# A change to a kernel

A Trainium2 kernel in raw Bass. Each change is traced through the code before it is run; then its result is given, and at the end why.

## The inputs

The reference program's inputs, by name, type and shape:

~~~text
x: float32 [32, 112, 256]
ctx_1024: float32 [32, 375, 256]
mask_BxS2_bk1: bool [32, 375]
L0_attn_q_a: float32 [16, 256, 64]
L0_attn_q_b: float32 [16, 64, 16]
L0_attn_k_a: float32 [16, 256, 64]
L0_attn_k_b: float32 [16, 64, 16]
L0_attn_v_w: float32 [256, 256]
L0_attn_v_b: float32 [256]
L0_attn_o_w: float32 [256, 256]
L0_attn_o_b: float32 [256]
L0_xattn_Wq: float32 [256, 512]
L0_xattn_Wkv: float32 [256, 1024]
L0_xattn_Wo: float32 [512, 256]
L0_xattn_ln_x_g: float32 [256]
L0_xattn_ln_x_b: float32 [256]
L0_xattn_ln_l_g: float32 [256]
L0_xattn_ln_l_b: float32 [256]
L0_xattn_ln_o_g: float32 [256]
L0_xattn_ln_o_b: float32 [256]
L0_ffn_router_w: float32 [256, 8]
L0_ffn_router_b: float32 [8]
L0_ffn_W1: float32 [8, 256, 128]
L0_ffn_b1: float32 [8, 128]
L0_ffn_W2: float32 [8, 128, 256]
L0_ffn_b2: float32 [8, 256]
L1_attn_W_DQ: float32 [256, 64]
L1_attn_W_UQ: float32 [64, 256]
L1_attn_W_QR: float32 [64, 128]
L1_attn_W_DKV: float32 [256, 64]
L1_attn_W_UK: float32 [64, 256]
L1_attn_W_UV: float32 [64, 256]
L1_attn_W_KR: float32 [256, 8]
L1_attn_W_O: float32 [256, 256]
L1_xattn_Wq: float32 [256, 256]
L1_xattn_Wk: float32 [256, 256]
L1_xattn_Wv: float32 [256, 256]
L1_xattn_Wo: float32 [256, 256]
L1_xattn_bo: float32 [256]
L1_ffn_wq: float32 [256, 256]
L1_ffn_wk: float32 [256, 256]
L1_ffn_wv: float32 [256, 256]
L1_ffn_wp: float32 [256, 256]
L1_ffn_wo: float32 [256, 256]
L1_ffn_ln1_g: float32 [256]
L1_ffn_ln1_b: float32 [256]
L1_ffn_ln2_g: float32 [256]
L1_ffn_ln2_b: float32 [256]
L1_ffn_sel_w: float32 [256, 32]
L1_ffn_keys: float32 [32, 256, 128]
L1_ffn_values: float32 [32, 128, 256]
~~~

## The kernel

This version passes the check below. Parts that the changes do not touch are left out, as marked.

~~~python
from contextlib import ExitStack
import numpy as np
import concourse.bass as bass
from concourse import mybir
F32 = mybir.dt.float32
U8 = mybir.dt.uint8
ACT = mybir.ActivationFunctionType
ALU = mybir.AluOpType
AX_X = mybir.AxisListType.X
P = 128
T = 112
D = 256
DC = D // P
H = 16
HD = D // H
SLOT = 32
HS = P // SLOT
HG = H // HS
S2 = 375
CC = 3
CK = S2 // CC
KQ = S2 + T
XH, XD = 8, 64
# ... lines 24 to 27 left out
RPW = RP + 1
EPS = 1e-5
BIG = 1.5e38
CONST = {}
# ... lines 32 to 41 left out
TOKENS = 32 * T
TILES = TOKENS * K1 // P + E1 - 1
PADDED = TILES + 1
REGION = TOKENS
FAR = 1e7
PART = {}
for _name, _width in (("earlier", T), ("upto", E1), ("slot0", E1), ("reply", 4 * K1), ("step", TOKENS // P), ("tile", PADDED), ("limit", TILES)):
# ... lines 49 to 59 left out
def constants():
    c = np.zeros((P, ALL_W), np.float32)
    def put(name, a):
        at, width = (CONST if name in CONST else PART if name in PART else PART0)[name]
# ... lines 64 to 70 left out
    put("keep0", np.tile(np.where(causal, BIG, -BIG), (1, HS)))
    put("keep1T", np.tile(np.where(causal.T, 80.0, -1e30), (1, HS)))
    inv = (1.0 / np.float32(10000.0) ** (np.arange(0, HD, 2, dtype=np.float32) / np.float32(HD))).astype(np.float32)
    at = np.concatenate([np.arange(S2), np.arange(T)]).astype(np.float32)
    ang = (at[:, None] * inv[None, :]).astype(np.float32)
    put("cosX", np.tile(np.cos(ang).T, (P // 8, 1)))
    put("sinX", np.concatenate([np.tile(-np.sin(ang).T, (8, 1)), np.tile(np.sin(ang).T, (8, 1))]))
# ... lines 78 to 99 left out
    put("slot0", np.tile(np.arange(E1) * REGION + 1, (P, 1)))
    put("reply", np.arange(T)[:, None] * K1 + (np.arange(4)[:, None] * T * K1 + np.arange(K1)[None, :]).reshape(1, -1))
    put("step", np.tile(np.arange(TOKENS // P) * P, (P, 1)))
    put("tile", np.tile(np.arange(PADDED), (P, 1)))
# ... lines 104 to 106 left out
    put("slot00", np.tile(np.arange(E0) * REGION + 1, (P, 1)))
    put("reply0", np.arange(T)[:, None] * K0 + (np.arange(4)[:, None] * T * K0 + np.arange(K0)[None, :]).reshape(1, -1))
    put("step0", np.tile(np.arange(TOKENS // P) * P, (P, 1)))
    put("tile0", np.tile(np.arange(PADDED0), (P, 1)))
# ... lines 111 to 118 left out
    def __init__(self, eng, sem, once=None):
        self.eng, self.sem, self.once = eng, sem, once
# ... lines 121 to 127 left out
    def enter(self, first=1):
        self.loop, self.first, self.per = self.n, first, self.k
# ... lines 130 to 160 left out
def at_least(eng, sem, n):
    if not isinstance(n, int) or n > 0:
        eng.wait_ge(sem, n)
class Ring:
# ... lines 165 to 168 left out
    def count(self, c, e):
# ... lines 170 to 189 left out
    def take(self, eng, c, e):
        eng.wait_ge(self.full[c % self.size], self.count(c, e) + 1)
# ... lines 192 to 194 left out
    def emptied(self, eng, c, e):
        eng.wait_ge(self.free[c % self.size], self.count(c, e) + 1)
def decoder(nc, t):
    NB = t["x"].shape[0]
    whole = ExitStack()
    with whole:
        def allocators(stack, tag):
            def sb(name, shape, dt=F32):
                return stack.enter_context(nc.sbuf_tensor(f"{tag}_{name}", shape, dt))
            def psum(name, shape=(P, 512)):
                return stack.enter_context(nc.psum_tensor(f"{tag}_{name}", list(shape), F32))
# ... lines 206 to 214 left out
            return sb, psum, sem
        sb, _, _ = allocators(whole, "g")
        X = sb("residual", [P, NB, D])
        C = sb("constants", [P, CONST_W])
        half = sb("minus_half", [P, 4])
        def const(name, parts=P):
            at, width = CONST[name]
            return C[0:parts, at:at + width]
        G = dict(NB=NB, X=X, constants=C, const=const, half=half, alloc=allocators, t=t)
        with ExitStack() as layer1:
            sb, _, sem = allocators(layer1, "d1")
            G["empty"], G["emptied"] = sb("empty", [P, D + 2]), sem("emptied")
            G["slots"] = nc.dram_tensor("expert_slots", [E1 * REGION + P, D + 2], F32).ap()
            G["replies"] = nc.dram_tensor("expert_replies", [TOKENS * K1 + P * TILES, D], F32).ap()
            G["slots0"] = nc.dram_tensor("first_slots", [E0 * REGION + P, D + 2], F32).ap()
            G["replies0"] = nc.dram_tensor("first_replies", [TOKENS * K0 + P * TILES0, D], F32).ap()
# ... lines 231 to 241 left out
            with ExitStack() as both:
                sb, _, sem = allocators(both, "c1")
                G["contexts"], G["context_loaded"] = [sb(f"context{i}", [P, CC, D]) for i in range(3)], sem("context_loaded")
# ... lines 245 to 252 left out
def load_layer0(nc, G, stack, background):
    t, NB = G["t"], G["NB"]
    sb, _, sem = G["alloc"](stack, "w0")
# ... lines 256 to 274 left out
    with ExitStack() as own:
        sbt, psum, sem = G["alloc"](own, "p0")
        low = {n: (sbt(f"{n}a", [P, H // 2, D]), sbt(f"{n}b", [P, H // 2, 2 * HD])) for n in ("q", "k")}
        bank = [psum(f"bank{i}") for i in range(4)]
# ... lines 279 to 340 left out
        self.age = {name: self.NORMALISE if name in normalise or name in self.BANKLESS else
                    self.FINISH + (name in late) if name in ("spread", "project") else self.PREPARE for name in names}
# ... lines 343 to 349 left out
def frames(eng, NB, body, chain=None, ahead=AHEAD, behind=BEHIND, turns=2, unroll=None):
# ... lines 351 to 368 left out
def attention(nc, G, stack, cfg):
    NB, const = G["NB"], G["const"]
    plan = cfg.plan
    U = plan.units
    sb, psum, sem = G["alloc"](stack, cfg.tag)
    scores = [psum("scores0"), psum("scores1")]
    flipped = [psum("flipped0"), psum("flipped1")]
    heads_out = cfg.heads_out = [psum("heads_out0"), psum("heads_out1")]
    ring = cfg.ring = Ring([psum("ring0"), psum("ring1")], [sem("ring_full0"), sem("ring_full1")],
# ... lines 378 to 389 left out
    cfg.inverse_rows, cfg.normed = sb("inverse_rows", [P, 4 * T]), sb("normed", [P, 4 * T])
    scored, scores_free, maxed, tops_ready = sem("scored"), sem("scores_free"), sem("maxed"), sem("tops_ready")
    exped, turned, copied, valued = sem("exped"), sem("turned"), sem("copied"), sem("valued")
# ... lines 393 to 395 left out
    cfg.normed_ready = sem("normed_ready")
    cfg.scores_free, cfg.valued, cfg.wide_ready = scores_free, valued, wide_ready
# ... lines 398 to 404 left out
    def pieces(part, e, par, s, *more, skip=None):
        for name in plan.steps.get(s, ()):
            age = plan.age[name]
# ... lines 408 to 425 left out
    def _(pe):
        cfg.pe_start(pe)
        def body(e, par):
            for s in range(U):
                if unit(e, s, 0):
                    b, u, n = unit(e, s, 0)
                    at_least(pe, scores_free if cfg.bounds else exped, n - 1)
                    cfg.pe_scores(pe, b, u, par, scores[u % 2]).then_inc(scored, 1)
                if unit(e, s, 2):
                    b, u, n = unit(e, s, 2)
                    pe.wait_ge(exped, n + 1)
# ... lines 437 to 440 left out
                    ins.then_inc(turned, 1)
# ... lines 442 to 456 left out
    def _(act):
        cfg.act_start(act)
        def body(e, par):
            for s in range(U):
                if unit(e, s, 2):
                    b, u, n = unit(e, s, 2)
                    act.wait_ge(turned, n + 1)
# ... lines 464 to 466 left out
                if unit(e, s, cfg.exp_lag):
# ... lines 468 to 479 left out
                    ins.then_inc(exped, 1)
# ... lines 481 to 489 left out
    def _(dve):
        chain = Chain(dve, dve_chain, once=dve_once)
        cfg.dve_start(dve, chain)
        def body(e, par):
            for s in range(U):
                if unit(e, s, 0):
# ... lines 496 to 503 left out
                    nc.vector.tensor_reduce(top[0:T, u % 2, :], hold if cfg.bounds else bank, AX_X,
                                            ALU.max).then_inc(maxed, 1)
                    dve.wait_ge(maxed, n + 1)
# ... lines 507 to 510 left out
                if s == 1 and not missing(e - 3):
                    b = e - 3
                    dve.wait_ge(exped, (b + 1) * U)
# ... lines 514 to 516 left out
class Flow:
    def __init__(self, banks, steps, bankless=("stats", "scale", "scores", "bound", "exp"), ahead=AHEAD, behind=BEHIND, turns=2, unroll=None):
        self.banks, self.names, self.bankless = banks, [name for name, _ in steps], bankless
        self.ahead, self.behind, self.turns, self.unroll = ahead, behind, turns, unroll
        self.age = dict(steps)
        self.order = [name for name in self.names if name not in bankless]
        self.n = len(self.order)
    def spot_of(self, name, b):
        return self.order.index(name), b + self.age[name]
class Timetable(Flow):
    def __init__(self, banks, steps, bankless, NB, turns, behind, grouped, until):
        super().__init__(banks, steps, bankless, ahead=NB, behind=behind, turns=turns)
        self.grouped, self.until, self.NB = grouped, until, NB
        self.spots = {}
        for e in range(NB + behind):
            for name in self.order:
                if self.due(name, e - self.age[name]):
                    self.spots[name, e - self.age[name]] = len(self.spots)
        self.n = -(-len(self.spots) // banks) * banks
    def due(self, name, b):
        if name in self.grouped and b % 4 != 3:
            return False
        return 0 <= b < self.until.get(name, self.NB)
    def spot_of(self, name, b):
        return self.spots[name, b], 0
# ... lines 542 to 548 stand in the diff
    cfg.psum = psum
    cfg.allocate(sb, sem)
    block = stack.enter_context(nc.Block())
    def missing(b):
        return isinstance(b, int) and not 0 <= b < NB
    def pieces(part, e, par, skip=None):
        for name in plan.names:
            age = plan.age[name]
            if isinstance(plan, Timetable):
                if plan.due(name, e - age):
                    part(name, e - age, (par - age) % plan.turns, plan.spots.get((name, e - age)), 0)
                continue
            c = None if name in plan.bankless else plan.order.index(name)
            if not missing(e - age):
                part(name, e - age, (par - age) % plan.turns, c, e)
# ... lines 564 to 590 left out
class Norm:
    def __init__(self, sb, sem, tag):
        self.stats, self.mv = sb(f"stats{tag}", [P, 6]), sb(f"mv{tag}", [P, 2])
        self.var, self.rstd = sb(f"var{tag}", [P, 1]), sb(f"rstd{tag}", [P, 1])
        self.var_ready, self.rstd_ready = sem(f"var_ready{tag}"), sem(f"rstd_ready{tag}")
class Phase:
    pairs = False
    bounds = True
# ... lines 599 to 604 stand in the diff
        self.NB = G["NB"]
    def sync(self, sp):
        pass
    def pool_start(self, pool, chain):
        pass
    def dve_start(self, dve, chain):
# ... lines 611 to 615 left out
    def allocate_norm(self, sb, sem, tag=""):
# ... lines 617 to 624 left out
        self.nc.gpsimd.tensor_tensor(n.rstd[0:T, :], n.var[0:T, :], self.G["half"][0:T, 0:1],
                                     ALU.pow).then_inc(n.rstd_ready, 1)
# ... lines 627 to 631 left out
        bank = ring.claim(pe, c, e)
# ... lines 633 to 668 left out
    def ready_all(self, eng, names, b, claimed=None):
        last = {}
        if isinstance(self.plan, Timetable):
            for c, name in sorted((self.plan.spots[name, b], name) for name in names):
                last[c % self.ring.size] = (c, name)
            for _, name in last.values():
                self.ready(eng, name, b, claimed)
            return
        for name in names:
            c, age = self.plan.order.index(name), self.plan.age[name]
            bank = c % self.ring.size
            if claimed is None or claimed % self.ring.size != bank:
                if bank not in last or (age, c) > last[bank][0]:
                    last[bank] = ((age, c), name)
        for _, name in last.values():
            self.ready(eng, name, b)
# ... lines 685 to 693 left out
        bank = self.ring.claim(pe, c, body)
# ... lines 695 to 700 left out
        bank = self.ring.claim(pe, c, body)
# ... lines 702 to 709 left out
        bank = self.ring.claim(pe, c, body)
# ... lines 711 to 715 left out
        bank = self.ring.take(act, c, body)
        self.ring.freed(self.nc.scalar.activation(dst, src_of(bank), ACT.Copy), c)
class FirstDispatch:
# ... lines 719 to 721 left out
    PE = ("gT0", "gT1", "route", "rank")
    ACT = ("gT0", "gT1", "route", "gcopy")
    DVE = ("gstats", "gnorm", "gscale", "route", "choose1", "choose2", "choose3", "tag")
# ... lines 725 to 728 left out
        Q, E, K, NB = self.Q, E0, K0, G["NB"]
        self.slot_of = sb("slot_of", [P, NB, K], mybir.dt.int32)
        flat = {n: W1[n][:].rearrange("p c n -> p (c n)") for n in ("rq", "rk", "rv", "ro")}
        self.xT = [flat["rq"][:, 0:Q * T], flat["rk"][:, 0:Q * T]]
# ... lines 733 to 740 left out
        self.stats = flat["ro"][:, 288:312].rearrange("p (q s) -> p q s", q=Q)
# ... lines 742 to 745 left out
    def part(self, name, parts=P):
        at, width = PART0[name]
# ... lines 748 to 758 left out
    def sync(self, sp):
        at = CONST["keep0"][0]
        sp.dma_start(self.G["constants"][:, at:at + ALL_W - TABLE_W], self.G["t"]["constants"][:, TABLE_W:ALL_W]).then_inc(self.loaded, 16)
# ... lines 762 to 780 left out
            gp.tensor_tensor(self.rstd[0:T, :], self.var[0:T, :], self.G["half"][0:T, 0:self.Q], ALU.pow).then_inc(self.rstd_ready, 1)
# ... lines 782 to 795 left out
        bank = ring.claim(pe, c, 0)
# ... lines 797 to 819 left out
    def act(self, act, name, b, c):
# ... lines 821 to 824 left out
        elif name == "route":
            act.wait_ge(self.logits_ready, g + 1)
            score = self.score[0:T, :, :]
            nc.scalar.activation(score, score, ACT.Exp).then_inc(self.score_ready, 1)
# ... lines 829 to 832 left out
    def dve(self, dve, name, b, c, chain):
        nc, ring, phase, Q, E, K = self.nc, self.phase.ring, self.phase, self.Q, E0, K0
        X, g = self.G["X"], b // Q
# ... lines 836 to 839 left out
        if name == "gstats":
            nc.vector.bn_stats(self.stats[0:T, b % Q, :], X[0:T, b, :]).then_inc(self.measured, 1)
# ... lines 842 to 914 left out
class LatentAttention(Phase):
    tag = "x0"
    scale = XD ** -0.5 * XD ** -0.5
# ... lines 918 to 920 left out
        self.plan = Timetable(4, [("s0", 2), ("s1", 2), ("heads0", 3), ("k0", 1), ("k1", 1), ("s2", 2), ("heads1", 3),
                                  ("q0", 1), ("f0", 2), ("gs0", 10), ("n0", 2), ("n1", 2), ("v0", 1), ("f1", 2), ("f2", 2),
                                  ("s3", 2), ("f3", 2), ("k2", 1), ("n2", 2), ("v1", 1), ("v2", 1), ("f4", 2), ("gscale", 4),
                                  ("n3", 2), ("stats", 0), ("f5", 2), ("rank", 6), ("gT0", 4), ("gs1", 10), ("gT1", 4),
                                  ("again", 0), ("k3", 1), ("project", 3), ("route", 5), ("v3", 1), ("f6", 2), ("choose2", 6),
                                  ("q1", 1), ("scale", 0), ("finish", 3), ("ctx0", 0), ("f7", 2), ("ctx1", 0), ("gstats", 3),
# ... lines 927 to 932 left out
    def allocate(self, sb, sem):
# ... lines 934 to 957 left out
        self.exped, self.inverse_ready, self.weighted = sem("exped"), sem("inverse_ready"), sem("weighted")
        self.normed_ready, self.power_ready = sem("normed_ready"), sem("power_ready")
        self.dispatch.allocate(self, sb, sem)
    def sync(self, sp):
        self.dispatch.sync(sp)
        def used(before):
            sp.wait_ge(self.ctx_ready, before + 1)
            sp.wait_ge(self.mask_used, before + 1)
# ... lines 966 to 977 left out
            self.nc.gpsimd.tensor_tensor(self.crstd[0:CK, :], self.cvar[0:CK, :], self.G["half"][0:CK, 0:CC],
                                         ALU.pow).then_inc(self.crstd_ready, 1)
# ... lines 980 to 995 left out
    def pe(self, pe, name, b, par, c, body):
# ... lines 997 to 1036 left out
        elif name in ("s0", "s1", "s2", "s3"):
# ... lines 1038 to 1042 left out
            for i in range(2):
                half = slice(XD * i, XD * (i + 1))
                at = 512 * (2 * (m % 2) + i)
# ... lines 1046 to 1132 left out
    def dve(self, dve, name, b, par, c, body, chain):
        nc, ring, X = self.nc, self.ring, self.X
# ... lines 1135 to 1191 left out
        elif name == "finish":
            project, at = self.plan.spot_of("project", b)
# ... lines 1194 to 1204 left out
    def load(b, par, before=None):
# ... lines 1206 to 1224 left out
class Streamed(Phase):
# ... lines 1226 to 1230 left out
    def pe_heads(self, pe, b, par, c, body):
        bank = self.ring.claim(pe, c, body)
        pe.wait_ge(self.exped, b + 1)
# ... lines 1234 to 1238 left out
    def pe_probs(self, pe, name, b, c, body):
        j = int(name[1])
        bank = self.ring.claim(pe, c, body)
        pe.wait_ge(self.exped, b + 1)
# ... lines 1243 to 1247 left out
        bank = self.ring.claim(pe, c, body)
# ... lines 1249 to 1262 left out
        bank = self.ring.claim(pe, c, body)
# ... lines 1264 to 1269 left out
        bank = self.ring.claim(pe, c, body)
# ... lines 1271 to 1277 left out
        bank = self.ring.claim(pe, c, body)
# ... lines 1279 to 1291 left out
        bank = ring.take(dve, c, body)
# ... lines 1293 to 1298 left out
        bank = self.ring.take(dve, c, body)
        self.ring.freed(self.nc.vector.tensor_tensor(self.X[0:T, b, :], bank[0:T, 0:D], self.X[0:T, b, :], ALU.add), c)
class CausalAttention(Streamed):
    tag = "a0"
    scale = HD ** -0.5
    def __init__(self, nc, G, W):
        super().__init__(nc, G, W)
        self.plan = Flow(4, [("stats", 0), ("scores", 2), ("f0", 3), ("k", 1), ("bound", 2), ("f1", 3), ("f2", 3), ("scale", 0),
                             ("top", 2), ("f3", 3), ("bias", 0), ("less", 2), ("onT", 4), ("q", 1), ("heads", 3), ("xT", 0),
                             ("v", 1), ("exp", 2), ("back", 3), ("project", 4)],
                         bankless=("stats", "scale", "bias", "scores", "bound", "top", "less", "exp"))
    def allocate(self, sb, sem):
# ... lines 1311 to 1313 left out
        self.xT = [sb(f"xT{i}", [P, DC, T]) for i in range(2)]
# ... lines 1315 to 1322 left out
        self.lessened, self.exped = sem("lessened"), sem("exped")
    def sync(self, sp):
# ... lines 1325 to 1331 left out
        slots, empty = self.G["slots0"], self.G["empty"]
# ... lines 1333 to 1335 left out
        sp.dma_start(slots[E0 * REGION:E0 * REGION + P, :], empty[:, :]).then_inc(self.G["emptied0"], 16)
# ... lines 1337 to 1345 left out
    def pe(self, pe, name, b, par, c, body):
# ... lines 1347 to 1353 left out
        elif name == "scores":
            self.ready_all(pe, ("q", "k"), b)
            at_least(pe, self.bounded, b)
            for f in range(DC):
                for p in range(2):
                    for j in range(HS):
                        rows = slice(SLOT * j, SLOT * (j + 1))
                        at = 512 * j + (2 * f + p) * T
# ... lines 1362 to 1376 left out
    def act(self, act, name, b, par, c, body):
# ... lines 1378 to 1380 left out
        elif name == "q":
            bank = ring.take(act, c, body)
            for p in range(2):
                ins = nc.scalar.activation(self.q[par][:, p, :, :].rearrange("p f t -> p (f t)"), bank[:, 0:DC * T], ACT.Copy,
                                           scale=self.const("parity")[:, p:p + 1])
# ... lines 1386 to 1393 left out
        elif name == "exp":
            act.wait_ge(self.lessened, b + 1)
            self.reuse(act, "f3", b)
            nc.scalar.activation(self.probs[0:T, :, :], self.held[0:T, :, :], ACT.Exp, scale=self.scale).then_inc(self.exped, 1)
# ... lines 1398 to 1410 left out
    def dve(self, dve, name, b, par, c, body, chain):
        nc, ring, X = self.nc, self.ring, self.X
# ... lines 1413 to 1424 left out
        elif name == "bound":
            dve.wait_ge(self.scored, b + 1)
            at_least(dve, self.exped, b)
            nc.vector.scalar_tensor_tensor(
                self.held[0:T, :, :].rearrange("t (j i) k -> t j (i k)", j=HS),
                self.scores[0:T, :].rearrange("t (j c) -> t j c", c=512)[:, :, 0:4 * T], -BIG,
                bc(self.const("keep0", T), 1, HS), ALU.max, ALU.min).then_inc(self.bounded, 1)
# ... lines 1432 to 1443 left out
class RotaryAttention(Streamed):
    tag = "a1"
    scale = 24 ** -0.5
    def __init__(self, nc, G, W):
        super().__init__(nc, G, W)
        self.plan = Flow(4, [("stats", 0), ("scores", 2), ("turnk", 1), ("onT", 4), ("scale", 0), ("q", 1), ("heads", 3),
                             ("bound", 2), ("kc", 1), ("xT", 0), ("turnq", 1), ("v", 1), ("c", 0), ("kr", 0), ("exp", 2),
                             ("project", 4), ("back", 3)])
    def allocate(self, sb, sem):
        self.norm = self.allocate_norm(sb, sem)
        self.allocate_end(sb, sem)
        self.xn, self.xT = sb("xn", [P, D]), sb("xT", [P, DC, T])
# ... lines 1456 to 1464 left out
        self.set_up, self.scored, self.clipped_ready, self.exped = sem("set_up"), sem("scored"), sem("clipped_ready"), sem("exped")
    def sync(self, sp):
# ... lines 1467 to 1469 left out
        for b, context in enumerate(self.G["contexts"]):
            at_least(sp, self.G["context_loaded"], 16 * b)
            sp.dma_start(context[0:CK, :, :], self.G["t"]["ctx_1024"][b].rearrange("(c p) d -> p c d", p=CK)).then_inc(
# ... lines 1473 to 1481 left out
    def pe(self, pe, name, b, par, c, body):
        nc, ring, W = self.nc, self.ring, self.W
        if name == "scores":
# ... lines 1485 to 1487 left out
            for g in range(HG):
                for a in range(HS):
                    slot = slice(SLOT * a, SLOT * (a + 1))
# ... lines 1491 to 1533 left out
    def act(self, act, name, b, par, c, body):
# ... lines 1535 to 1547 left out
        elif name == "exp":
            act.wait_ge(self.clipped_ready, b + 1)
            self.nc.scalar.activation(self.probsT[par][0:T, :, :], self.clipped[0:T, :, :], ACT.Exp,
                                      scale=self.scale).then_inc(self.exped, 1)
# ... lines 1552 to 1555 left out
    def dve(self, dve, name, b, par, c, body, chain):
        nc, ring, X, const = self.nc, self.ring, self.X, self.const
# ... lines 1558 to 1565 left out
        elif name == "bound":
            dve.wait_ge(self.scored, b + 1)
            at_least(dve, self.exped, b)
            nc.vector.scalar_tensor_tensor(self.clipped[0:T, :, :],
                                           self.scores[0:T, :].rearrange("t (a c) -> t a c", c=512)[:, :, 0:HG * T], -80.0,
                                           bc(const("keep1T", T), 1, HS), ALU.max, ALU.min).then_inc(self.clipped_ready, 1)
# ... lines 1572 to 1585 left out
        elif name == "kc":
            bank = ring.take(dve, c, body)
            ring.freed(nc.vector.tensor_tensor(self.k[par][:], bank[:, 0:HG * T].rearrange("p (g t) -> p g t", g=HG),
                                               bc(self.kr_turned[:, :], 1, HG), ALU.add), c)
        elif name == "back":
            self.dve_back(dve, b, c, body, chain)
        elif name == "project":
            self.dve_project(dve, b, c, body)
# ... lines 1594 to 1608 stand in the diff
        N = self.plan.turns
        self.ctx = self.G["contexts"]
        self.ctxT = [sb(f"ctxT{i}", [P, DC, S2]) for i in range(N)]
        self.xn, self.xT = sb("xn", [P, D]), sb("xT", [P, DC, T])
        self.kq_raw, self.kq_swapped = sb("kq_raw", [P, DC, KQ]), sb("kq_swapped", [P, DC, KQ])
        self.kq_part, self.kq = sb("kq_part", [P, DC, KQ]), sb("kq", [P, DC, KQ])
        self.slots = [sb(f"slots{i}", [P, HG, KQ]) for i in range(N)]
        self.v = [sb(f"v{i}", [P, CC, H, SLOT]) for i in range(N)]
        self.top, self.top_wide = sb("top", [P, HG, HS]), sb("top_wide", [P, HG, P])
        self.q = sb("q", [P, HG, T])
        self.probsT = sb("probsT", [P, CC, HS, HG * T])
        self.ctx_loaded, self.swapped, self.slotted = self.G["context_loaded"], sem("swapped"), sem("slotted")
        self.xn_ready, self.x_biased, self.turned, self.set_up = sem("xn_ready"), sem("x_biased"), sem("turned"), sem("set_up")
        self.wide_ready = sem("wide_ready")
        self.scored, self.maxed = [sem(f"scored{i}") for i in range(2)], [sem(f"maxed{i}") for i in range(2)]
        self.flipped_ready, self.exped = sem("flipped_ready"), sem("exped")
        self.place_ready = sem("place_ready")
    def sync(self, sp):
        NB, ctx = self.NB, self.G["t"]["ctx_1024"]
        def load(b, par):
            sp.dma_start(self.ctx[par][0:CK, :, :],
                         ctx[b].rearrange("(c p) d -> p c d", p=CK)).then_inc(self.ctx_loaded, 16)
# ... lines 1631 to 1649 left out
    def place_half(self, eng, half, par):
        for r in range(2):
            for a in range(HS):
                src = 64 * half + 8 * (HS * r + a)
                dst = SLOT * a + 8 * half
                eng.dma_start(self.slots[par][dst:dst + 8, r::2, :], self.kq[src:src + 8, :, :]).then_inc(self.slotted, 16)
    def set_up_tiles(self, i):
        gp = self.nc.gpsimd
        gp.tensor_copy(self.slots[i][:, :, 0:S2], bc(bc(self.const("row16"), 1, HG)[:, :, 0], 2, S2)).then_inc(self.set_up, 1)
        gp.memset(self.slots[i][:, :, S2:KQ], 0.0).then_inc(self.set_up, 1)
# ... lines 1660 to 1662 left out
    def tiles_set_up(self, eng, b):
        if isinstance(b, int) and b < self.plan.turns:
            eng.wait_ge(self.set_up, 3 * (b + 1) + 1)
    def pool(self, pool, name, b, par, chain):
        if name == "stats":
            self.norm_power(pool, self.norm, b)
            if isinstance(b, int) and 1 <= b <= self.plan.turns:
                self.set_up_tiles(b - 1)
        elif name == "rope":
            pool.wait_ge(self.turned, b + 1)
            self.tiles_set_up(pool, b)
            if not isinstance(b, int) or b > 2:
                pool.wait_ge(self.flipped_ready, CC * (b - 2))
            pool.sem_inc(self.place_ready, 1)
    def pe(self, pe, name, b, par, c, body):
        nc, ring, W = self.nc, self.ring, self.W
# ... lines 1679 to 1691 stand in the diff
            bank = ring.claim(pe, c, body)
            pe.wait_ge(self.wide_ready, b + 1)
            for g in range(HG):
                ins = nc.tensor.transpose(bank[:, g * T:(g + 1) * T], self.top_wide[0:T, g, :],
                                          self.const("ident", T)[:, 0:T])
            ring.filled(ins, c)
        elif name[0:2] == "tr":
            i = int(name[2])
            if i == 0:
                self.ready(pe, "put", b)
            self.bank_free(pe, name, b)
# ... lines 1703 to 1709 stand in the diff
            f = int(name[3])
            bank = ring.claim(pe, c, body)
            if f == 0:
                pe.wait_ge(self.ctx_loaded, 16 * (b + 1))
            for i in range(CC):
                ins = nc.tensor.transpose(bank[:, i * CK:(i + 1) * CK], self.ctx[par][0:CK, i, f * P:(f + 1) * P],
                                          self.const("ident", CK)[:, 0:CK])
# ... lines 1717 to 1721 left out
        elif name in ("k0", "k1"):
# ... lines 1723 to 1733 left out
        elif name in ("headsA", "headsB"):
            bank = ring.claim(pe, c, body)
            pe.wait_ge(self.exped, (b + 1) * CC)
            if name == "headsA":
                self.ready_all(pe, ("v0", "v1", "v2"), b, c)
            first = 0 if name == "headsA" else 2
# ... lines 1740 to 1747 left out
        elif name in ("back0", "back1"):
            bank = ring.claim(pe, c, body)
            first = 2 * int(name[4])
# ... lines 1751 to 1755 left out
        elif name == "onT":
            bank = ring.claim(pe, c, body)
            self.ready_all(pe, ("back0", "back1"), b, c)
# ... lines 1759 to 1763 left out
        elif name == "project":
            self.pe_project(pe, b, c, body, W["co"])
    def act(self, act, name, b, par, c, body):
        if name in ("ctx0", "ctx1"):
            self.copy_out(act, c, body, self.ctxT[par][:, int(name[3]), :], lambda bank: bank[:, 0:S2])
        elif name == "xT":
            self.copy_out(act, c, body, self.xT[:].rearrange("p f t -> p (f t)"), lambda bank: bank[:, 0:DC * T])
# ... lines 1771 to 1785 stand in the diff
                          lambda bank: bank[0:CK, 0:D].rearrange("t (h d) -> t h d", h=H))
        elif name[0:2] == "tr":
            i = int(name[2])
# ... lines 1789 to 1796 stand in the diff
            self.reuse(act, "back1" if first else "back0", b)
# ... lines 1798 to 1814 stand in the diff
            self.norm_stats(self.norm, X[0:T, b, :], chain)
        elif name == "scale":
            self.reuse(dve, "xT", b)
            self.norm_scale(dve, self.norm, b, self.xn[0:T, :], X[0:T, b, :]).then_inc(self.xn_ready, 1)
            nc.vector.tensor_tensor(X[0:T, b, :], X[0:T, b, :], self.W["cb"][0:T, :], ALU.add).then_inc(self.x_biased, 1)
# ... lines 1820 to 1829 stand in the diff
                self.reuse(dve, "put", b)
                wide = self.top_wide[0:T, :, :].rearrange("t g (a s) -> t g a s", s=SLOT)[:, :, :, HD]
                nc.vector.tensor_scalar(wide, self.top[0:T, :, :], -1.0, None, ALU.mult).then_inc(self.wide_ready, 1)
        elif name == "rope":
            self.ready_all(dve, ("q", "k0", "k1"), b)
            nc.vector.tensor_tensor(self.kq_part[:], self.kq_raw[:], bc(const("cosX"), 1, DC), ALU.mult)
            dve.wait_ge(self.swapped, 32 * (b + 1))
            at_least(dve, self.slotted, 256 * b)
            chain.link(nc.vector.tensor_tensor(self.kq[:], self.kq_swapped[:], bc(const("sinX"), 1, DC), ALU.mult))
            nc.vector.tensor_tensor(self.kq[:], self.kq[:], self.kq_part[:], ALU.add).then_inc(self.turned, 1)
        elif name == "put":
            bank = ring.take(dve, c, body)
            at_least(dve, self.flipped_ready, b * CC)
            ring.freed(nc.vector.tensor_tensor(self.q[:], bank[:, 0:HG * T].rearrange("p (g t) -> p g t", g=HG),
# ... lines 1844 to 1857 left out
class Dispatch:
# ... lines 1859 to 1861 left out
    PE = ("gT0", "gT1", "route", "rank")
    ACT = ("gT0", "gT1", "route", "gcopy")
    DVE = ("gstats", "gnorm", "gscale", "choose1", "choose2", "choose3", "tag")
# ... lines 1865 to 1880 left out
        self.xT = [W1[n][:, 0:Q * T] for n in ("aq", "akc")]
# ... lines 1882 to 1885 left out
    def part(self, name, parts=P):
        at, width = PART[name]
# ... lines 1888 to 1893 left out
        self.stats, self.mv = sb("gstats", [P, Q, 6]), sb("gmv", [P, Q, 2])
# ... lines 1895 to 1922 left out
            gp.tensor_tensor(self.rstd[0:T, :], self.var[0:T, :], self.G["half"][0:T, 0:self.Q], ALU.pow).then_inc(self.rstd_ready, 1)
# ... lines 1924 to 1937 left out
        bank = ring.claim(pe, c, 0)
# ... lines 1939 to 1956 left out
            nc.tensor.matmul(bank[0:T, 0:Q * E], self.part("earlier", T), self.more[g % 2][0:T, :, :].rearrange("t q e -> t (q e)"),
                             start=True, stop=False)
# ... lines 1959 to 1961 left out
    def act(self, act, name, b, c):
        nc, ring, Q = self.nc, self.phase.ring, self.Q
        g = b // Q
        if name in ("gT0", "gT1"):
# ... lines 1966 to 1969 left out
            ring.freed(nc.scalar.activation(self.xT[f], bank[:, 0:Q * T], ACT.Identity, bias=self.ln[:, 1, f:f + 1],
                                            scale=self.ln[:, 0, f:f + 1]), c)
# ... lines 1972 to 1980 left out
    def dve(self, dve, name, b, c, chain):
# ... lines 1982 to 1987 left out
        if name == "gstats":
            phase.ready(dve, "project", b)
            nc.vector.bn_stats(self.stats[0:T, b % Q, :], S[0:T, b, :]).then_inc(self.measured, 1)
# ... lines 1991 to 2052 left out
class RelativeAttention(Streamed):
    tag = "r1"
    scale = HD ** -0.5
# ... lines 2056 to 2069 left out
    def allocate(self, sb, sem):
# ... lines 2071 to 2091 left out
        self.topped, self.lessened, self.exped = sem("topped"), sem("lessened"), sem("exped")
# ... lines 2093 to 2143 left out
    def pe(self, pe, name, b, par, c, body):
# ... lines 2145 to 2151 left out
        elif name == "scores":
            self.ready(pe, "k", b)
            pe.wait_ge(self.positioned[1], b + 2 if not isinstance(b, int) else min(b + 2, self.NB))
            at_least(pe, self.added, b)
            for f in range(DC):
                for p in range(2):
                    for j in range(HS):
                        rows = slice(SLOT * j, SLOT * (j + 1))
                        at = 512 * j + (2 * f + p) * T
# ... lines 2161 to 2163 left out
        elif name in ("pos0", "pos1"):
# ... lines 2165 to 2171 left out
            for p in range(2):
                for j in range(HS):
                    rows = slice(SLOT * j, SLOT * (j + 1))
                    at = 512 * j + p * RPW
# ... lines 2176 to 2266 left out
def layer1_weights(nc, G, stack):
# ... lines 2268 to 2274 left out
    R = 64
# ... lines 2276 to 2281 left out
    slots = [(heads(W["aq"], 0, R)[:, :, 0:HD], t["L1_attn_W_UQ"].rearrange("r (h d) -> r h d", h=H)),
# ... lines 2283 to 2286 left out
    for name, source in (("cq", "x_qT"), ("ck", "x_kT")):
        for f in range(DC):
            for c in range(DC):
                for half in range(2):
                    at = c * P + 64 * half
# ... lines 2292 to 2316 left out
def first_experts(nc, G, M, W1, ahead):
    NB, X, const = G["NB"], G["X"], G["const"]
    E, K, Q, R, N = E0, K0, 4, 8, 6
# ... lines 2320 to 2322 left out
    slots, replies, spare = G["slots0"], G["replies0"], E * REGION
    weights, b2, part = M["weights"], M["b2"], there.part
    with ExitStack() as stack:
        sb, psum, sem = G["alloc"](stack, "m0")
# ... lines 2327 to 2455 left out
        def _(act):
# ... lines 2457 to 2474 left out
            def reply(j):
# ... lines 2476 to 2478 left out
                nc.scalar.activation(rows[:, R + j % R, 0:D], bank[j % 2][:, 0:D], ACT.Copy,
                                     scale=rows[:, j % R, D + 1:D + 2]).then_inc(reply_ready, 1)
# ... lines 2481 to 2543 left out
def routed_experts(nc, G, layer1, W1):
# ... lines 2545 to 2550 left out
    R = 12
    slots, replies, spare = G["slots"], G["replies"], E * REGION
    with ExitStack() as stack:
        sb, psum, sem = G["alloc"](stack, "m1")
# ... lines 2555 to 2558 left out
        stats = sb("stats", [P, Q, 6])
# ... lines 2560 to 2578 left out
        turned, xT_ready, routed, score_ready = sem("turned"), sem("xT_ready"), sem("routed"), sem("score_ready")
# ... lines 2580 to 2700 left out
        def _(act):
# ... lines 2702 to 2709 left out
            for f in range(DC):
                act.wait_ge(turned, f + 1)
                nc.scalar.activation(xT[:, f, :], bank[f][:, 0:Q * T], ACT.Identity, bias=ln[:, 1, f:f + 1],
                                     scale=ln[:, 0, f:f + 1]).then_inc(xT_ready, 1)
# ... lines 2714 to 2722 left out
            def reply(j):
# ... lines 2724 to 2726 left out
                nc.scalar.activation(rows[:, R + j % R, 0:D], bank[j % 2][:, 0:D], ACT.Copy,
                                     scale=rows[:, j % R, D + 1:D + 2]).then_inc(reply_ready, 1)
# ... lines 2729 to 2874 left out
~~~

## The check

Each version is built for the chip and then run in the instruction-level simulator with its race detector on. The run must end, and the outputs must be finite and agree with the reference within bounds. A version can fail by a data race, a semaphore race, a deadlock, NaN or inf, wrong values, a read of memory that it has not written, or a refusal by the build. The simulator fills memory that was never written with NaN and refuses most reads of bytes that still belong to an earlier tile.

## Change 1, to the kernel above

~~~diff
--- before.py
+++ after.py
@@ -542,7 +542,7 @@
 def stream(nc, G, stack, cfg):
     NB, plan = G["NB"], cfg.plan
     sb, psum, sem = G["alloc"](stack, cfg.tag)
-    cfg.scores = psum("scores", (P, HS * 512))
+    cfg.scores = psum("scores", (P, cfg.score_banks * 512))
     cfg.ring = Ring([psum(f"ring{i}") for i in range(plan.banks)], [sem(f"ring_full{i}") for i in range(plan.banks)],
                     [sem(f"ring_free{i}") for i in range(plan.banks)], plan.n)
     dve_chain, dve_once = sem("dve_chain"), sem("dve_once")
@@ -599,6 +599,7 @@
     scale = 1.0
     together = 1
     exp_lag = 1
+    score_banks = HS
     def __init__(self, nc, G, W):
         self.nc, self.G, self.W = nc, G, W
         self.X, self.const = G["X"], G["const"]
@@ -1594,15 +1595,22 @@
 class ContextAttention(Streamed):
     tag = "x1"
     scale = HD ** -0.5
+    score_banks = 6
     def __init__(self, nc, G, W):
         super().__init__(nc, G, W)
-        self.plan = Flow(4, [("g0", 3), ("h0", 3), ("headsB", 5), ("g1", 3), ("h1", 3), ("k0", 1), ("stats", 0),
-                             ("tr0", 4), ("v0", 2), ("scale", 0), ("q", 1), ("tr1", 4), ("back0", 5), ("back1", 5),
-                             ("k1", 1), ("g2", 3), ("h2", 3), ("onT", 5), ("ctx0", 0), ("g3", 3), ("ctx1", 0), ("h3", 3),
-                             ("xT", 0), ("v1", 2), ("rope", 1), ("tr2", 4), ("v2", 2), ("put", 3), ("project", 5),
-                             ("headsA", 4)],
+        self.plan = Flow(2, [("h0", 3), ("g0", 3), ("headsB", 5), ("tr0", 4), ("g1", 3), ("q", 1), ("back0", 5),
+                             ("tr1", 4), ("k1", 1), ("k0", 1), ("stats", 0), ("scale", 0), ("back1", 5), ("h1", 3),
+                             ("g2", 3), ("onT", 5), ("rope", 1), ("v0", 2), ("ctx0", 0), ("tr2", 4), ("v1", 2),
+                             ("xT", 0), ("h2", 3), ("g3", 3), ("h3", 3), ("ctx1", 0), ("headsA", 4), ("v2", 2),
+                             ("project", 5), ("put", 3)],
                          bankless=("tr0", "tr1", "tr2", "g0", "h0", "g1", "h1", "g2", "h2", "g3", "h3", "rope", "stats", "scale"),
                          ahead=8, behind=5, turns=3, unroll=12)
+        self.first_pair = {"g0": 0, "g1": 0, "g2": 2, "g3": 1, "h0": 1, "h1": 0, "h2": 2, "h3": 0,
+                           "tr0": 1, "tr1": 0, "tr2": 0}
+        names = [name for name in self.plan.names if name in self.first_pair]
+        self.score_names = names
+        self.last_maximum = [name for name in names if name[0] in "gh"][-1]
+        self.last_raw = [name for name in self.plan.names if name in ("q", "k0", "k1")][-1]
     def allocate(self, sb, sem):
         self.norm = self.allocate_norm(sb, sem)
         self.allocate_end(sb, sem)
@@ -1679,13 +1687,14 @@
         slots = self.slots[par]
         if name in ("g0", "g1", "g2", "g3", "h0", "h1", "h2", "h3"):
             g, half = int(name[1]), "gh".index(name[0])
-            if name == "g0":
+            if name == self.score_names[[n[0] in "gh" for n in self.score_names].index(True)]:
                 pe.wait_ge(self.slotted, 256 * (b + 1))
                 self.tiles_set_up(pe, b)
             self.bank_free(pe, name, b)
             for a in range(2 * half, 2 * half + 2):
                 slot = slice(SLOT * a, SLOT * (a + 1))
-                ins = nc.tensor.matmul(self.scores[0:T, 512 * a:512 * a + S2], slots[slot, g, S2:KQ], slots[slot, g, 0:S2],
+                at = 512 * (2 * self.first_pair[name] + a % 2)
+                ins = nc.tensor.matmul(self.scores[0:T, at:at + S2], slots[slot, g, S2:KQ], slots[slot, g, 0:S2],
                                        start=True, stop=True)
             ins.then_inc(self.scored[half], 1)
         elif name == "put":
@@ -1703,7 +1712,8 @@
             for g in range(HG):
                 for a in range(HS):
                     slot = slice(SLOT * a, SLOT * (a + 1))
-                    ins = nc.tensor.matmul(self.scores[0:CK, 512 * a + g * T:512 * a + (g + 1) * T],
+                    at = 512 * (2 * self.first_pair[name] + a) + g * T
+                    ins = nc.tensor.matmul(self.scores[0:CK, at:at + T],
                                            slots[slot, g, i * CK:(i + 1) * CK], self.q[slot, g, :], start=True, stop=True)
             ins.then_inc(self.flipped_ready, 1)
         elif name in ("ctx0", "ctx1"):
@@ -1771,15 +1781,11 @@
         elif name == "q":
             at_least(act, self.turned, b)
             self.copy_out(act, c, body, self.kq_raw[:, :, S2:KQ], lambda bank: bank[:, 0:DC * T].rearrange("p (g t) -> p g t", g=DC))
+            self.exchange(act, name, b)
         elif name in ("k0", "k1"):
-            if name == "k0":
-                at_least(act, self.turned, b)
+            at_least(act, self.turned, b)
             self.copy_out(act, c, body, self.kq_raw[:, int(name[1]), 0:S2], lambda bank: bank[:, 0:S2])
-            if name == "k1":
-                self.ready_all(act, ("q", "k0", "k1"), b)
-                for i in range(2):
-                    act.dma_start(self.kq_swapped[64 * i:64 * (i + 1), :, :],
-                                  self.kq_raw[64 * (1 - i):64 * (2 - i), :, :]).then_inc(self.swapped, 16)
+            self.exchange(act, name, b)
         elif name in ("v0", "v1", "v2"):
             self.tiles_set_up(act, b)
             self.copy_out(act, c, body, self.v[par][0:CK, int(name[1]), :, 0:HD],
@@ -1789,8 +1795,9 @@
             act.wait_ge(self.flipped_ready, b * CC + i + 1)
             if i == 0:
                 self.reuse(act, "headsB", b)
+            at = 1024 * self.first_pair[name]
             self.nc.scalar.activation(self.probsT[0:CK, i, :, :],
-                                      self.scores[0:CK, :].rearrange("t (a c) -> t a c", c=512)[:, :, 0:HG * T], ACT.Exp,
+                                      self.scores[0:CK, at:at + 2048].rearrange("t (a c) -> t a c", c=512)[:, :, 0:HG * T], ACT.Exp,
                                       scale=self.scale).then_inc(self.exped, 1)
         elif name in ("headsA", "headsB"):
             first = 0 if name == "headsA" else 2
@@ -1798,17 +1805,34 @@
             self.copy_out(act, c, body, self.heads_raw[:, first * T:(first + 2) * T], lambda bank: bank[:, 0:2 * T])
         elif name == "onT":
             self.act_onT(act, b, c, body)
+    def exchange(self, act, name, b):
+        if name == self.last_raw:
+            self.ready_all(act, ("q", "k0", "k1"), b)
+            for i in range(2):
+                act.dma_start(self.kq_swapped[64 * i:64 * (i + 1), :, :],
+                              self.kq_raw[64 * (1 - i):64 * (2 - i), :, :]).then_inc(self.swapped, 16)
+    def pairs_of(self, name):
+        first = self.first_pair[name]
+        return {first, first + 1} if name[0] == "t" else {first}
     def bank_free(self, pe, name, b):
-        if name[0] in "gh":
-            g = int(name[1])
-            at_least(pe, self.maxed["gh".index(name[0])], b * HG + g)
-            at_least(pe, self.exped, (b - 1) * CC + (2 if g > 1 else 0))
-        else:
-            i = int(name[2])
-            at_least(pe, self.exped, b * CC + i)
-            n = (b + 1) * HG + (HG if i == 2 else 2)
-            for half in range(2):
-                pe.wait_ge(self.maxed[half], min(n, self.NB * HG) if isinstance(b, int) else n)
+        names, age = self.score_names, self.plan.age
+        here = names.index(name)
+        waits = {}
+        for pair in self.pairs_of(name):
+            for back in range(1, 2 * len(names)):
+                frame, at = divmod(here - back, len(names))
+                other = names[at]
+                if pair not in self.pairs_of(other):
+                    continue
+                before = b + (age[name] - age[other] + frame)
+                if isinstance(b, int) and not 0 <= before < self.NB:
+                    continue
+                i = int(other[-1])
+                sem, per = (self.exped, CC) if other[0] == "t" else (self.maxed["gh".index(other[0])], HG)
+                waits[other] = (sem, before * per + i + 1)
+                break
+        for sem, count in waits.values():
+            pe.wait_ge(sem, count)
     def dve(self, dve, name, b, par, c, body, chain):
         nc, ring, X, const = self.nc, self.ring, self.X, self.const
         if name == "stats":
@@ -1820,10 +1844,11 @@
         elif name in ("g0", "g1", "g2", "g3", "h0", "h1", "h2", "h3"):
             g, half = int(name[1]), "gh".index(name[0])
             dve.wait_ge(self.scored[half], b * HG + g + 1)
+            at = 1024 * self.first_pair[name]
             nc.vector.tensor_reduce(self.top[0:T, g, 2 * half:2 * half + 2],
-                                    self.scores[0:T, 1024 * half:1024 * (half + 1)].rearrange("t (a c) -> t a c", c=512)[:, :, 0:S2],
+                                    self.scores[0:T, at:at + 1024].rearrange("t (a c) -> t a c", c=512)[:, :, 0:S2],
                                     AX_X, ALU.max).then_inc(self.maxed[half], 1)
-            if name == "h3":
+            if name == self.last_maximum:
                 self.tiles_set_up(dve, b)
                 for half in range(2):
                     dve.wait_ge(self.maxed[half], b * HG + HG)
~~~

### Trace

1. The hunks in order.
 - `cfg.scores` is sized by `score_banks` instead of HS.
 - `Phase.score_banks = HS` becomes the default. ContextAttention takes 6 score banks and `Flow(2, ...)`, with a new part order and the tables `first_pair`, `score_names`, `last_maximum`, `last_raw`.
 - PE g/h: the `slotted` wait moves to the first g/h name, and bank addresses come from `first_pair`. PE tr: likewise, four banks.
 - ACT q/k0/k1: each waits for `turned`; the `swapped` DMAs move into `exchange`. ACT tr reads at a new base.
 - `bank_free` is rewritten over `maxed` and `exped`.
 - DVE g/h reads at a new base, and `top_wide` is written at `last_maximum`.

2. PSUM space. HS = 4, so it was 4 + 4 = 8 banks and is now 6 + 2 = 8. The scores tensor has 3072 columns. tr0 has base pair 1, so it covers columns 1024 to 3071; tr1 and tr2 have base 0, columns 0 to 2047; g2 and h2 use 2048 to 3071. Each matmul writes 375 columns, or 112 columns ending at 448 within its bank. The other phases keep HS. Everything fits and no matmul crosses a bank.

3. Names and ages, in order: h0(3), g0(3), tr0(4), g1(3), tr1(4), h1(3), g2(3), tr2(4), h2(3), g3(3), h3(3). Pairs: 1; 0; 1,2; 0; 0,1; 0; 2; 0,1; 2; 1; 0. `last_maximum` is h3. In q, k1, k0 order `last_raw` is k0. The first g/h name is h0, which precedes g0 on PE, so the moved `slotted` wait covers all eight.

4. Does `bank_free` find the right predecessor? `before = b + (age[name] - age[other] + frame)` is the block that `other` handles in that frame.
 - h0 of b=0 (e=3): no candidate block exists, and no wait is needed.
 - tr0 of b=0 (e=4): pair 1 finds h0 of b=1, `maxed[1]` >= 1*4+0+1 = 5; pair 2 finds h2 of b=0, frame -1, `maxed[1]` >= 3. The keys are distinct names, so both waits are emitted.
 - tr1 of b: pair 0 finds g1 of b+1, `maxed[0]` >= 4(b+1)+2; pair 1 finds tr0 of b, `exped` >= 3b+1.
 - h1 of b: pair 0 finds tr1 of b-1, `exped` >= 3(b-1)+2.
 - tr0 of NB-1: h0 of NB is out of range, so the search passes to g3 of NB-1, `maxed[0]` >= 4(NB-1)+4.

 DVE increments each `maxed` in order 0..3 and ACT increments `exped` in order tr0, tr1, tr2, so the counts name the right reads. The search spans 21 steps, nearly two frames, enough for one missing frame. Could one dictionary key hide a needed wait? If two pairs find the same name, they find the same trip, so nothing is lost.

5. Bank conflicts. After h0 writes banks 2 and 3 from rows 64 and 96, tr0 writes them from rows 0 and 32. The Trainium skill's PSUM page says different row tiles may not access one bank at the same time. The wait for `maxed[1]` comes after h0's matmuls and their DVE read, so the two writes are apart. Within tr, each `a` has its own bank. ACT on tr0 holds banks 2 to 5 while PE goes on to g1 in banks 0 and 1. No overlap remains.

6. Do the readers match? DVE reads `at:at+1024` as two 512-column halves, into which `a % 2` put slots 2*half and 2*half+1, matching `top[.., 2*half:2*half+2]`. ACT reads four banks in `a` order. All read columns are written: 375 and 448.

7. The two-bank ring. Its order is headsB 0, q 1, back0 2, k1 3, k0 4, back1 5, onT 6, v0 7, ctx0 8, v1 9, xT 10, ctx1 11, headsA 12, v2 13, project 14, put 15. n = 16 divides by 2. The `count` and `skip` lines are left out. In `exchange`, `ready_all` picks k1 for bank 1 (c=3, after q) and k0 for bank 0, so q's copy is covered by the later k1 claim. For headsA, v0, v1 and v2 all lie in bank 1 and v2 is last. For onT (bank 0, claimed), back0 is covered by the claim and back1 is awaited.

8. k1 now precedes k0 on PE. The PE wait on ctxT is left out; if it stood on k0 only, would k1 read early? Block e-1's ctx0 (bank 0) and ctx1 (bank 1) are freed before later claims in those banks: xT, headsA, project, headsB, back0 in bank 0; v2, put, q in bank 1. PE makes these claims before k1, so it has waited for both copies either way. The suspicion closes.

9. `kq_raw` and `kq_swapped`. q, k1 and k0 of b each wait for `turned` >= b, so rope of b-1 has read `kq_raw` and `kq_swapped`; rope itself waited for `swapped` 32*b, which closes the earlier DMA's read. The count of two DMAs of 16 per block is unchanged, and the wait asks for the full total.

10. Single buffers under the new order. xT is copied by ACT with no visible wait, but PE runs q (of e-1) before xT (of e); the skill's tensor page says matmuls complete in program order, so xT's full signal follows q. v: headsB of b runs in frame b+5 before v0 of b+3. probsT: headsB of b-1 precedes tr0 of b in frame b+4. `q`: put of b+1 is last in frame b+4, after tr2 of b, and waits for `flipped_ready`. top: h3's `tensor_scalar` reads it and increments `wide_ready`, PE waits for that at put, and DVE waits for put's bank before the next frame's h0 writes top. heads_raw: back0 of b-1 precedes headsA of b in frame b+4.

11. Can the order cycle? Pool's rope in frame e waits for `flipped_ready` of tr2 (block e-4), which follows rope in the plan. tr2 needs h1's maximum, tr1's exp and the ring claims; none needs that Pool signal, which feeds h0 two frames later and the next rope. `wide_ready` from h3 precedes put; stats precedes scale, which precedes xT; ctx0 precedes ctx1. Other waits point back, so no cycle is found.

12. Symbolic trips. With 8 static frames ahead, `before` lies between e-6 and e-3, which is in range, so unconditional waits are reachable.

13. Weighing. The riskiest access is tr0's write over four banks shared with h0 and h2; `waits[other] = (sem, before * per + i + 1)`, with one search per pair, closes it. The residue is the unprinted ring skip code with two banks. The forecast is a pass.

Verdict before the run: it passes the check (chance of passing: 86 in 100).

### Result

The version passed the check.

## Why change 1 passed

A near version failed with a data race:

~~~text
PsumBankConflict: PSUM bank conflict (core 0): PE WRITE(x1_scores) and the earlier DVE READ(x1_scores) both use PSUM bank 0, partitions 0-31, and nothing orders them: the earlier instruction is DVE instruction #2828 and engine PE is only synchronized with DVE instructions through #2827.
Prior Instruction I-24161 : DVE TensorReduce wait:S[x1_scored0]>=2 out=[dt.float32@x1_top_set+4:[[16, 112], [1, 2]]] in=[dt.float32@x1_scores_set:[[3072, 112], [512, 2], [1, 375]]] op=AluOpType.max axis=AxisListType.X  update:S[x1_maxed0]++1
[cut]
~~~

From that version to this one:

~~~diff
--- before.py
+++ after.py
@@ -1826,10 +1826,9 @@
                     continue
                 before = b + (age[name] - age[other] + frame)
-                if isinstance(b, int) and before >= self.NB:
+                if isinstance(b, int) and not 0 <= before < self.NB:
                     continue
                 i = int(other[-1])
                 sem, per = (self.exped, CC) if other[0] == "t" else (self.maxed["gh".index(other[0])], HG)
-                if not isinstance(b, int) or before >= 0:
-                    waits[other] = (sem, before * per + i + 1)
+                waits[other] = (sem, before * per + i + 1)
                 break
         for sem, count in waits.values():
~~~

The place most easily broken is the start-up frame, where a predecessor in plan order does not exist. For h1 of b=0, `bank_free` walks back from h1 over pair 0 and meets tr1 first, with `before` = 0 + (3 - 4 + 0) = -1. The line `if isinstance(b, int) and not 0 <= before < self.NB:` skips that block and the walk continues to g1 of b=0. That gives `maxed[0]` >= 0*4+1+1 = 2, so PE waits for DVE's read of banks 0 and 1.

The near version skipped only `before >= self.NB`. At tr1 of block -1 it stored no wait and reached `break`, so g1 was never considered. Its message fits: the earlier access is a DVE TensorReduce with `wait:S[x1_scored0]>=2`, reading from the start of `x1_scores_set`, which is g1 of b=0. The PE write is not named; it is likely h1 of b=0. By the same code h3 of b=0 would stop at tr2 of block -1 instead of reaching h1 (not run apart).

The deciding rule is in the message and in the skill's PSUM page alike: TensorE and VectorE accesses to one bank must be ordered. The code supplies that order through the skip.

On a chip. No chip run of this version is shown, and a pass in the simulator leaves that open.

The trace in hindsight. The forecast was right. It rested on step 4, which traced the search and its skip at `tr0 of NB-1`, giving `maxed[0]` >= 4(NB-1)+4; the near version has that skip too, so this case does not tell the two apart. One statement there is false at b=0: "h1 of b: pair 0 finds tr1 of b-1". Block -1 is skipped and g1 of b=0 is found, so the wait is `maxed[0]` >= 2. Likewise "tr1 of b: pair 0 finds g1 of b+1" is false at b=NB-1: g1 and g0 of NB are skipped and h3 of NB-1 is found, so the wait is `maxed[1]` >= 4(NB-1)+4. The trace ran h0 and tr0 at b=0, but not the fall-through that the near version lacked. Steps 7 and 8 rested partly on left-out ring and k0/k1 lines; the pass settles in the simulator the doubts about the two-bank ring, the k1 order and a cycle.

To carry over. When waits are derived by searching back for the previous user of a shared PSUM bank, run the first block by hand: a user that does not exist yet must be skipped so the search goes on, not end it without a wait.
